# A change to a kernel

A Trainium2 kernel in raw Bass. Each change is traced through the code before it is run; then its result is given, and at the end why.

## The inputs

From the reference program:

~~~python
kernel_name = 'mk_sandwich_d1_jaxref_r4_061a62'
~~~

The reference program's inputs, by name, type and shape:

~~~text
L0_attn_hidden_states: float32 [2, 1024, 512]
L0_attn_w_qkv: float32 [512, 1536]
L0_attn_b_qkv: float32 [1536]
L0_attn_w_proj: float32 [512, 512]
L0_attn_b_proj: float32 [512]
L0_ffn_gate_w: float32 [8, 512]
L0_ffn_w1: float32 [8, 352, 512]
L0_ffn_w2: float32 [8, 512, 352]
L0_ffn_w3: float32 [8, 352, 512]
L0_ffn_sw1: float32 [352, 512]
L0_ffn_sw2: float32 [512, 352]
L0_ffn_sw3: float32 [352, 512]
L0_ffn_expert_bias: float32 [8]
~~~

## The kernel

This version passes the check below. Parts that the changes do not touch are left out, as marked.

~~~python
import math
from contextlib import ExitStack
import numpy as np
import concourse.bass as bass
from concourse import mybir
F32 = mybir.dt.float32
F32R = mybir.dt.float32r
BF16 = mybir.dt.bfloat16
U32 = mybir.dt.uint32
I32 = mybir.dt.int32
ALU = mybir.AluOpType
ACT = mybir.ActivationFunctionType
AXIS = mybir.AxisListType
P = 128
B, S, D = 2, 1024, 512
HEADS, HD = 16, 32
GROUPS = HEADS // 4
STEPS = B * GROUPS
DC = D // P
CH = 512
HALVES = S // CH
CHUNKS = B * HALVES
TT = CH // P
QT = S // P
HID = 352
MT = 3
MROWS = [128, 128, HID - 256]
E = 8
EPS = 1e-5
MASKED = -1e30
QMID = 256
def slopes():
    start = 2.0 ** (-2.0 ** (-(math.log2(HEADS) - 3)))
    return np.array([start * start ** i for i in range(HEADS)], np.float32)
def listed():
    e, n = np.arange(E), np.arange(8)
    return np.concatenate([e, TS + REGION * e, np.tile(TS * n, E),
                           (n[None, :] <= e[:, None]).reshape(-1), np.arange(TILES),
                           E ** np.arange(PACKED)]).astype(np.float32)
# ... lines 40 to 42 left out
    rel = np.where(c <= p, HD * (c - p), MASKED).astype(np.float32)
# ... lines 44 to 56 left out
    def __init__(self, sem, per_turn):
        self.sem, self.per_turn, self.n, self.base = sem, per_turn, 0, 0
    def turn(self, index):
        assert self.n in (0, self.per_turn), self.n
        self.base, self.n = index * self.per_turn, 0
    def start(self, base):
        self.base, self.n = base, 0
    def post(self, ins):
        ins.then_inc(self.sem, 1)
        self.n += 1
    @property
    def count(self):
        return self.base + self.n
    def link(self, eng, ins):
        self.post(ins)
        eng.wait_ge(self.sem, self.count)
SCORE_UNITS = [(pair, qc, j) for pair in range(2) for qc in range(2) for j in range(4 * qc + 4)]
MAX_UNITS = [(h, i) for h in range(4) for k in range(QT // 2) for i in (QT - 1 - k, QT // 2 - 1 - k)]
NS, NM = len(SCORE_UNITS), len(MAX_UNITS)
BATCHES = NS // 2
EARLY = 5
SHIFT_AHEAD = 3
MAX_PER_BATCH = [1, 2, 3, 3, 3, 3, 3, 3, 3, 3, 3, 2]
def spread_maxima():
    at = [[] for _ in range(STEPS * BATCHES)]
    for it in range(1, STEPS):
        end = it * BATCHES - SHIFT_AHEAD
        first, u, counts = end - BATCHES, 0, MAX_PER_BATCH
        if it == 1:
            n, u = end, EARLY
            first, counts = 0, [(NM - u + n - 1 - k) // n for k in range(n)]
        for g, count in zip(range(first, end), counts):
            at[g] += [(it, k) for k in range(u, u + count)]
            u += count
        assert u == NM
    return at
MAX_FROM = 12 - NM // DC
def max_in_a(g, d):
    n = (g - MAX_FROM) * DC + d
    return [n] if n >= 0 else []
def max_bank(u):
    return 2 * (u % 2)
def score_bank(v, e):
    return 3 + 2 * (v % 2) + e
VALUE_BANK = 7
INVERT_AT = 5
SHIFT_BANK, SHIFT_COLS = 2, slice(3 * P, 4 * P)
SHIFT_CLEAR = 1
MAX_AT = spread_maxima()
SHIFT_AT = {it * BATCHES - SHIFT_AHEAD: it for it in range(1, STEPS)}
PROJ_AT = [3, 4, 5, 6]
ROOTS_AT = [17, 22]
def group_of(v):
    pair, qc, _ = SCORE_UNITS[v]
    return 2 * pair + qc
GROUP_LAST = [max(v for v in range(NS) if group_of(v) == g) for g in range(4)]
GROUP_END = {v: g for g, v in enumerate(GROUP_LAST)}
TS = 256
TILES = (2 * B * S + E * (TS - 1)) // TS
REGION = TS + B * S
ROWS = E * REGION + TS
PACKED = 8
WORDS = -(-TILES // PACKED)
LISTED = 8 + E + 64 + 64 + TILES + PACKED
PLAN = [("proj", 1, 0), ("tr", 0, 0), ("tr", 0, 1), ("hilo", 0), ("proj", 1, 1), ("gate", 0),
# ... lines 122 to 135 left out
SEATED = [u for u in PLAN if u[0] in ("tr", "proj", "gate", "logits", "hid", "rank", "count")]
ROOTS = [(0, 0), (0, 1)] + [u[1:] for u in PLAN if u[0] == "root"]
SEATS = 4
RING = 4
G_PARTS = ((slice(0, P), slice(0, MT - 1)), (slice(0, MROWS[-1]), slice(MT - 1, MT)))
def slot(u):
    return SEATED.index(u) % SEATS
def bank(u):
    return 2 * slot(u)
def used(u):
    return SEATED.index(u) + 1
def freed(u):
    return SEATED.index(u) // SEATS + 1
def root_of(c, n):
    return ROOTS.index((c, n)) + 1
def tail_bank(c, t):
    return 4 * (c % 2) + t
A_CHAIN = 3
NORM_AT = 3
def build(nc, x_in, wqkv, bqk, bv, wp, bp, gate, fold, w1, w3, w2, sw1, sw3, sw2, eb,
          rel, pos, slp_in, ident_in, future_in, lists_in, upper_in, out):
    ctx = ExitStack()
    with ctx:
        def sem(name):
            return ctx.enter_context(nc.semaphore(name))
        def place(stack, name, shape, dt):
            return stack.enter_context(nc.sbuf_tensor(name, shape, dt))
        qk_d = nc.dram_tensor("qk_split", (STEPS, 2, 2, P, S), F32, kind="Internal").ap()
        v_d = nc.dram_tensor("v_rows", (CHUNKS, CH, D), F32, kind="Internal").ap()
        att_d = nc.dram_tensor("attended", (CHUNKS, GROUPS, P, CH), F32, kind="Internal").ap()
        x1_d = nc.dram_tensor("after_attention", (CHUNKS, P, TT, D), F32, kind="Internal").ap()
        xs_d = nc.dram_tensor("rows_by_expert", (ROWS, D), BF16, kind="Internal").ap()
        ro_d = nc.dram_tensor("results_by_tile", (TILES * TS, D), BF16, kind="Internal").ap()
        g_d = nc.dram_tensor("shared_hidden", (CHUNKS - 1, 2, P, MT, CH), F32, kind="Internal").ap()
        rec_d = nc.dram_tensor("one_over_sums", (STEPS, 4, S), F32, kind="Internal").ap()
        w13r = place(ctx, "w13r", [P, E, 2, DC, HID], BF16)
        w2r = place(ctx, "w2r", [P, E, MT, D], BF16)
        ident = place(ctx, "ident", [P, P], F32)
        identb = place(ctx, "identb", [P, P], BF16)
# ... lines 175 to 182 left out
        shift = place(ctx, "shift", [P, 4, QT], F32)
# ... lines 184 to 306 left out
        lower_e = lists[:, 80:144].rearrange("p (e f) -> p e f", f=8)
        eights = lists[:, 144 + TILES:144 + TILES + PACKED].rearrange("p (w j) -> p w j", w=1)
        number_s = lists[:, 144:144 + TILES].rearrange("p (s o) -> p s o", o=1)
        ps = ctx.enter_context(nc.psum_tensor("ps", [P, 8, 512], F32))
        wraw_third = [wraw[:, 0, :, :], wraw[:, 1, :, :], wraw_v[:, :, :]]
        ident_loaded = sem("ident_loaded")
        biases_in = sem("biases_in")
# ... lines 314 to 320 left out
        wraw_in = [sem(f"wraw_in{n}") for n in range(3)]
# ... lines 322 to 327 left out
        a_xn = sem("a_xn")
        a_tr = sem("a_tr")
        a_xhi = sem("a_xhi")
        a_xlo = sem("a_xlo")
        a_mm = sem("a_mm")
        a_hi = sem("a_hi")
        a_ev = sem("a_ev")
        qk_stored = [sem(f"qk_stored{n}") for n in range(4)]
        v_stored = [sem(f"v_stored{n}") for n in range(4)]
        b_tab = sem("b_tab")
        b_init = sem("b_init")
        b_rows_init = sem("b_rows_init")
        b_in = [[sem(f"b_in{n}{pair}") for pair in range(2)] for n in range(2)]
        b_vin = [sem(f"b_vin{n}") for n in range(2)]
        b_alibi = sem("b_alibi")
        b_kbias = sem("b_kbias")
        b_s1 = sem("b_s1")
        b_max = sem("b_max")
        b_shift = sem("b_shift")
        b_shT = sem("b_shT")
# ... lines 348 to 416 left out
        def wait_alone(eng, sem, value):
            eng.wait_ge(sem, value)
            eng.sem_inc(waited_alone, 1)
        @block.sync
        def _(sp):
            sp.dma_start(ident[:, :], ident_in).then_inc(ident_loaded, 16)
            wq = wqkv.rearrange("(d p) n -> p d n", p=P)
            x_chunks = x_in.rearrange("b (h t p) n -> (b h) p t n", h=HALVES, p=P)
            qk_chunks = qk_d.rearrange("(b g) t l p (h n) -> b h g t p l n", b=B, h=HALVES)
            def store_a(c, last):
                if not last:
                    wait_alone(sp, a_xn, c + 1)
                    sp.dma_start(x_a[:, :, :], x_chunks[c + 1]).then_inc(ax_in, 16)
                for g in range(12):
                    slot = g % 4
                    sp.wait_ge(a_ev, c * 12 + g + 1)
                    if g < 8:
                        sp.dma_start(qk_chunks[c // HALVES, c % HALVES, g % 4, g // 4],
                                     qk_out[:, slot, :, :].bitcast(F32)).then_inc(qk_stored[slot], 16)
                    else:
                        sp.dma_start(v_d[c, slot * P:(slot + 1) * P, :], v_out[:, slot, :]
                                     ).then_inc(v_stored[slot], 16)
            sp.dma_start(x_a[:, :, :], x_chunks[0]).then_inc(ax_in, 16)
            for third in range(3):
                sp.dma_start(wraw_third[third], wq[:, :, third * D:(third + 1) * D]
                             ).then_inc(wraw_in[third], 16)
            sp.dma_start(pos_b[:, :], pos).then_inc(b_tab, 16)
            sp.dma_start(slp[:, :, :], slp_in.rearrange("g p h -> p g h")).then_inc(b_tab, 16)
            sp.dma_start(bqk_a[:, :], bqk).then_inc(biases_in, 16)
            sp.dma_start(bv_a[:, :], bv).then_inc(biases_in, 16)
            v_steps = v_d.rearrange("(b c) (j p) (g d) -> b g p (c j) d", b=B, p=P, d=P)
            def load_values(it, pair):
                cols = slice(64 * pair, 64 * (pair + 1))
                sp.dma_start(v_st[it % 2][:, :, cols], v_steps[it // GROUPS, it % GROUPS, :, :, cols]
                             ).then_inc(b_vin[it % 2], 16)
            def load_pair(it, pair):
                if it >= 2:
                    sp.wait_ge(b_exp, 2 * ((it - 2) * NS + (pair + 1) * NS // 2))
                heads = slice(2 * pair, 2 * pair + 2)
                for t, dst, halves in ((0, q_st[it % 2], (0, 1, 0)), (1, k_st[it % 2], (0, 0, 1))):
                    for r, l in enumerate(halves):
                        sp.dma_start(dst[HD * r:HD * (r + 1), heads, :].bitcast(F32),
                                     qk_d[it, t, l, 64 * pair:64 * (pair + 1), :]
                                     .rearrange("(h d) n -> d h n", d=HD)).then_inc(b_in[it % 2][pair], 16)
                if it >= 2:
                    sp.wait_ge(b_pv, (it - 2) * NS + (pair + 1) * NS // 2)
                if it:
                    load_values(it, pair)
            def store_rows(it):
                rows = q_st[it % 2][:, :, :].bitcast(F32)
                sp.wait_ge(b_shhi, it + 1)
                sp.dma_start(rows[96:97, :, :].rearrange("p h (i n) -> p (h i) n", n=P),
                             shift_hi[:, :].bitcast(F32)).then_inc(b_rows, 16)
                sp.wait_ge(b_shlo, it + 1)
                sp.dma_start(rows[97:98, :, :].rearrange("p h (i n) -> p (h i) n", n=P),
                             shift_lo[:, :].bitcast(F32)).then_inc(b_rows, 16)
            def store_pair(it, pair):
                sp.wait_ge(b_raw, 4 * it + 2 * pair + 2)
                if pair == 0 and it:
                    sp.wait_ge(b_rec, it)
                for e in range(2):
                    row = 64 * pair + HD * e
                    sp.dma_start(sums[row:row + HD, :],
                                 raw[64 + HD * e:65 + HD * e, pair, :, :]
                                 .rearrange("p c (m n) -> p (c m) n", n=HD)).then_inc(sums_in[pair], 16)
                sp.dma_start(att_by_step(it)[64 * pair:64 * (pair + 1)], raw[0:64, pair, :, :]
                             ).then_inc(att_stored[pair], 16)
            def store_recips(it):
                sp.wait_ge(b_rec, it + 1)
                sp.dma_start(rec_d[it].rearrange("h (m n) -> (h m) n", n=HD), recips[:, :]
                             ).then_inc(recs_out, 16)
            def att_by_step(it):
                return att_d.rearrange("(b c) g p n -> b g p c n", c=HALVES)[it // GROUPS, it % GROUPS]
            with sp.Fori(0, CHUNKS - 1) as c:
                store_a(c, False)
            sp.wait_ge(w_lo_done, 3)
            sp.wait_ge(a_xn, CHUNKS)
            sp.wait_ge(a_tr, CHUNKS * DC)
            for s in range(4):
                sp.wait_ge(qk_stored[s], 16 * 2 * HALVES)
                sp.wait_ge(v_stored[s], 16 * HALVES)
            sp.dma_start(rel_b[:, :], rel).then_inc(b_tab, 16)
            load_pair(0, 0)
            load_pair(0, 1)
            store_a(CHUNKS - 1, True)
            store_rows(0)
            sp.wait_ge(a_mm, 12 * CHUNKS)
            load_values(0, 0)
            load_pair(1, 0)
            load_values(0, 1)
            load_pair(1, 1)
            load_pair(2, 0)
            store_pair(0, 0)
            store_rows(1)
            for s in range(4):
                sp.wait_ge(qk_stored[s], 16 * 2 * CHUNKS)
                sp.wait_ge(v_stored[s], 16 * CHUNKS)
            for it in range(1, STEPS - 2):
                load_pair(it + 1, 1)
                store_pair(it - 1, 1)
# ... lines 517 to 525 left out
            def load_rec(c, r):
                for h in range(4):
                    sp.dma_start(rec_c[HD * h:HD * (h + 1), :, :],
                                 rec_chunks[c // HALVES, c % HALVES, 2 * r:2 * r + 2, h, :]
                                 .partition_broadcast(HD)
                                 ).then_inc(c_rec, 16)
            def load_att(c):
                sp.dma_start(att_c[:, :, :], att_d[c].rearrange("g p n -> p g n")).then_inc(c_att, 16)
# ... lines 534 to 554 left out
            def heads_in(n):
                sp.wait_ge(c_proj, n)
                load_att(n)
                sp.wait_ge(c_mul, GROUPS * n)
                load_rec(n, 0)
            def recips_in(n):
                sp.wait_ge(c_mul, GROUPS * n + 2)
                load_rec(n, 1)
# ... lines 563 to 572 left out
            def residual_out(n):
                sp.wait_ge(c_x1, n + 1)
                sp.dma_start(x1_d[n], x_c[:, :, :]).then_inc(x1_stored, 16)
            def residual_in(n):
                sp.wait_ge(c_xn, n)
                sp.wait_ge(x1_stored, 16 * n)
                sp.dma_start(x_c[:, :, :], x_chunks[n]).then_inc(c_x, 16)
            def store_g(c):
                sp.wait_ge(c_glo, MT * (c + 1))
                for k, g in ((0, g_hi), (1, g_lo)):
                    for rows, tiles in G_PARTS:
                        sp.dma_start(g_d[c, k, rows, tiles, :], g[rows, tiles, :].bitcast(F32)
                                     ).then_inc(g_out, 16)
# ... lines 586 to 606 left out
            def tile_in(s):
                row = sp.value_load(tab_r[0:1, s:s + 1], min_val=0, max_val=ROWS - TS)
                if s >= 3:
                    sp.wait_ge(e_first, MT * (s - 2))
                sp.dma_start_transpose(xsT[:, s % 3, :, :], xs_d[bass.ds(row, TS), :]
                                       ).then_inc(xs_in[s % 3], 16)
            def load_g(c):
                for k, g in ((0, gin_hi[c]), (1, gin_lo[c])):
                    for rows, tiles in G_PARTS:
                        sp.dma_start(g[rows, tiles, :].bitcast(F32), g_d[c, k, rows, tiles, :]
                                     ).then_inc(g_in[c], 16)
            def load_x1(c):
                sp.dma_start(x1_t[c % 2][:, :, :], x1_d[c]).then_inc(f_x1[c % 2], 16)
            def store_y(c, h):
                sp.wait_ge(f_out[h], c + 1)
                sp.dma_start(out_chunks[c, :, 2 * h:2 * h + 2, :],
                             y_t[c % 2][:, 2 * h:2 * h + 2, :]).then_inc(y_stored[c % 2], 16)
# ... lines 624 to 645 left out
        def _(pool):
            pool.dma_start(future[:, :], future_in).then_inc(mask_in, 16)
            pool.dma_start(upper[:, :], upper_in).then_inc(upper_in_place, 16)
            pool.memset(ones_b[:, :], 1.0).then_inc(ones_set, 1)
            pool.memset(empty[:, :, :], 0.0).then_inc(ones_set, 1)
            pool.wait_ge(wraw_in[2], 16)
            for e in range(E):
                pool.dma_start(w13r[:, e, 0, :, :], w1[e].rearrange("(d p) n -> p d n", p=P)
                               ).then_inc(routed_in, 16)
                pool.dma_start(w13r[:, e, 1, :, :], w3[e].rearrange("(d p) n -> p d n", p=P)
                               ).then_inc(routed_in, 16)
                pool.dma_start(w2r[:, e, :, :], w2[e].rearrange("m p n -> p m n")
                               ).then_inc(routed_in, 16)
            pool.wait_ge(ones_set, 2)
            for e in range(E + 1):
                pool.dma_start(xs_d[REGION * e:REGION * e + TS, :].rearrange("(h p) n -> p h n", p=P),
                               empty[:, :, :].to_broadcast([P, TS // P, D])).then_inc(pads_in, 16)
            pool.wait_ge(b_tab, 48)
            pool.wait_ge(a_xn, CHUNKS)
            def alibi_table(it, h):
                if it or h >= 2:
                    wait_alone(pool, b_max, (it * 4 + h - 1) * QT)
                pool.tensor_scalar(alibi[h % 2][:, :], rel_b[:, :], slp[:, it % GROUPS, h:h + 1], None,
                                   ALU.mult).then_inc(b_alibi, 1)
            def tables(it):
                for h in range(2):
                    alibi_table(it, h)
                if it >= 2:
                    wait_alone(pool, b_exp, 2 * NS * (it - 1))
                for h in range(4):
                    last = pool.tensor_scalar(key_bias[it % 2][:, h, :], pos_b[:, 0:8],
                                              slp[:, it % GROUPS, h:h + 1], None, ALU.mult)
                last.then_inc(b_kbias, 1)
                for h in range(2, 4):
                    alibi_table(it, h)
            tables(0)
            pool.wait_ge(b_kbias, 1)
            pool.wait_ge(b_alibi, 4)
            pool.memset(k_st[0][96:98, :, :].bitcast(F32), 1.0).then_inc(b_rows_init, 1)
            pool.wait_ge(a_mm, 12 * CHUNKS)
            pool.wait_ge(b_rows_init, 1)
            pool.memset(ones[:, :], 1.0).then_inc(b_init, 1)
            tables(1)
            pool.wait_ge(b_kbias, 2)
            pool.wait_ge(b_alibi, 8)
            pool.memset(k_st[1][96:98, :, :].bitcast(F32), 1.0).then_inc(b_rows_init, 1)
            pool.wait_ge(b_rows_init, 2)
            for it in range(2, STEPS):
                tables(it)
            def normalise_heads(c):
                for g in range(GROUPS):
                    if g == 0:
                        wait_alone(pool, c_att, 16 * (c + 1))
                    if g % 2 == 0:
                        wait_alone(pool, c_rec, 16 * 4 * (2 * c + g // 2 + 1))
                    pool.tensor_tensor(att_c[:, g, :], att_c[:, g, :], rec_c[:, g % 2, :], ALU.mult
                                       ).then_inc(c_mul, 1)
# ... lines 703 to 745 left out
            def split_w(third):
                act.wait_ge(wraw_in[third], 16)
                act.copy(wqkv_hi[:, :, third * D:(third + 1) * D], wraw_third[third]
                         ).then_inc(w_hi_done, 1)
            def root_a(c):
                act.wait_ge(a_var, c + 1)
                act.activation(std_a[:, :], var_a[:, :], ACT.Sqrt).then_inc(a_std, 1)
            def high_a(c):
                for d in range(DC):
                    act.wait_ge(a_tr, c * DC + d + 1)
                    if d == 0 and not (isinstance(c, int) and c == 0):
                        act.wait_ge(a_mm, c * 12)
                    act.copy(xT_hi_a[:, d, :], ps[:, d, :]).then_inc(a_xhi, 1)
# ... lines 759 to 795 left out
            def shift_rows(it):
                act.wait_ge(b_shT, it + 1)
                if it:
                    act.wait_ge(b_rows, 32 * it)
                act.copy(shift_hi[:, :], ps[0:4 * QT, SHIFT_BANK, SHIFT_COLS]).then_inc(b_shhi, 1)
            def root(n):
                act.wait_ge(c_var, n)
                act.activation(std_c[:, :], var_c[:, :], ACT.Sqrt).then_inc(c_std, 1)
            def copy_out(it, g):
                act.wait_ge(b_pv, it * NS + GROUP_LAST[g] + 1)
                if g % 2 == 0 and it:
                    act.wait_ge(att_stored[g // 2], 16 * it)
                    act.wait_ge(sums_in[g // 2], 32 * it)
                act.copy(raw[:, g // 2, g % 2, :], ps[:, VALUE_BANK, :]).then_inc(b_raw, 1)
# ... lines 810 to 869 left out
            def expert_store(s):
                act.wait_ge(e_act, s + 1)
                act.wait_ge(e_dve, s + 1)
                act.dma_start(ro_d[TS * s:TS * (s + 1), :].rearrange("(h p) n -> p h n", p=P),
                              ro[:, s % 2, :, :]).then_inc(ro_out[s % 2], 16)
            def expert_out(s):
                act.wait_ge(e_down, 2 * s + 1)
                if s >= 2:
                    act.wait_ge(ro_out[s % 2], 16 * (s // 2))
                act.copy(ro[:, s % 2, 0, :], ps[:, 2 * s % 4, :]).then_inc(e_act, 1)
# ... lines 880 to 927 left out
        def _(dve):
            ca = Chain(a_chain, A_CHAIN)
            cc = Chain(c_chain, None)
            def norm_a(c):
                ca.turn(c)
                wait_alone(dve, ax_in, 16 * (c + 1))
                for t in range(TT):
                    last = dve.bn_stats(st_a[:, t, :], x_a[:, t, :])
                ca.post(last)
                wait_alone(dve, a_chain, ca.count)
                for t in range(TT):
                    last = dve.bn_aggr(mv_a[:, t, :], st_a[:, t, :])
                ca.link(dve, last)
                dve.tensor_scalar(var_a[:, :], mv_a[:, :, 1], EPS, None, ALU.add).then_inc(a_var, 1)
                dve.wait_ge(a_std, c + 1)
                ca.link(dve, dve.reciprocal(rstd_a[:, :], std_a[:, :]))
                for t in range(TT):
                    last = dve.tensor_scalar(xn_a[:, t, :], x_a[:, t, :], mv_a[:, t, 0:1],
                                             rstd_a[:, t:t + 1], ALU.subtract, ALU.mult)
                last.then_inc(a_xn, 1)
            def low_a(c):
                for d in range(DC):
                    dve.wait_ge(a_xhi, c * DC + d + 1)
                    dve.tensor_tensor(xT_lo_a[:, d, :], ps[:, d, :], xT_hi_a[:, d, :],
                                      ALU.subtract).then_inc(a_xlo, 1)
            def split_w(third):
                dve.wait_ge(w_hi_done, third + 1)
                dve.tensor_tensor(wqkv_lo[:, :, third * D:(third + 1) * D], wraw_third[third],
                                  wqkv_hi[:, :, third * D:(third + 1) * D], ALU.subtract
                                  ).then_inc(w_lo_done, 1)
            def row_max(it, u):
                h, i = MAX_UNITS[u]
                width = P * (i + 1)
                if u % QT == 0:
                    dve.wait_ge(b_alibi, it * 4 + h + 1)
                if u == 0 and it:
                    dve.wait_ge(b_shift, it)
                wait_alone(dve, b_s1, it * NM + u + 1)
                scores = ps[:, max_bank(u):max_bank(u) + 2, :].rearrange("p a b -> p (a b)")[:, 0:width]
                dve.tensor_tensor_reduce(
                    scores, scores,
                    alibi[h % 2][:, S - width:S], 1.0, -3e38, ALU.add, ALU.max,
                    rowmax[:, h, i:i + 1]).then_inc(b_max, 1)
            def shifts(it):
                dve.wait_ge(b_max, it * NM + NM)
                if it:
                    dve.wait_ge(b_shT, it)
                for h in range(4):
                    last = dve.scalar_tensor_tensor(
                        out=shift[:, h, :], in0=pos_b[:, 8:16], scalar=slp[:, it % GROUPS, h:h + 1],
                        in1=rowmax[:, h, :], op0=ALU.mult, op1=ALU.subtract)
                last.then_inc(b_shift, 1)
            def shift_low(it):
                dve.wait_ge(b_shhi, it + 1)
                dve.tensor_tensor(shift_lo[:, :], ps[0:4 * QT, SHIFT_BANK, SHIFT_COLS], shift_hi[:, :],
                                  ALU.subtract).then_inc(b_shlo, 1)
            def product_out(c, g):
                slot = g % 4
                if g < 8:
                    dve.wait_ge(a_hi, c * 8 + g + 1)
                    dve.scalar_tensor_tensor(
                        out=qk_out[:, slot, 1, :], in0=ps[:, 4 + slot, :],
                        scalar=bqk_a[:, g:g + 1], in1=qk_out[:, slot, 0, :],
                        op0=ALU.add, op1=ALU.subtract).then_inc(a_ev, 1)
                else:
                    dve.wait_ge(a_mm, c * 12 + g + 1)
                    dve.tensor_tensor(v_out[:, slot, :], ps[:, 4 + slot, :], bv_a[:, :],
                                      ALU.add).then_inc(a_ev, 1)
            def dve_a(c):
                for g in range(12):
                    product_out(c, g)
                    if g == NORM_AT:
                        norm_a(c + 1)
                low_a(c + 1)
                for slot in range(4):
                    dve.wait_ge(v_stored[slot], 16 * (c + 1))
            def last_dve_a(c):
                for g in range(12):
                    for d in range(DC):
                        for u in max_in_a(g, d):
                            if u == 0:
                                dve.wait_ge(b_tab, 48)
                            row_max(0, u)
                        if d == 1 and g:
                            product_out(c, g - 1)
                product_out(c, 11)
            norm_a(0)
            split_w(0)
            low_a(0)
            for third in range(1, 3):
                split_w(third)
            with dve.Fori(0, CHUNKS - 1) as c:
                dve_a(c)
            last_dve_a(CHUNKS - 1)
            def invert_sums(it):
                for pair in range(2):
                    dve.wait_ge(sums_in[pair], 32 * (it + 1))
                if it:
                    dve.wait_ge(recs_out, 16 * it)
                dve.reciprocal(recips[:, :], sums[:, :]).then_inc(b_rec, 1)
            shifts(0)
            shift_low(0)
            for u in range(EARLY):
                row_max(1, u)
            for g in range((STEPS - 1) * BATCHES):
# ... lines 1033 to 1040 left out
            def split_low(k):
                dve.wait_ge(c_shi, k + 1)
                dve.tensor_tensor(s13_lo[:, k, :, :], s13_raw[k][:, :, :], s13_hi[:, k, :, :],
                                  ALU.subtract).then_inc(c_slo, 1)
            def gathered():
                wait_alone(dve, c_chain, cc.count)
                for t in range(TT):
                    last = dve.bn_aggr(mv_c[:, t, :], st_c[:, t, :])
                cc.link(dve, last)
                dve.tensor_scalar(var_c[:, :], mv_c[:, :, 1], EPS, None, ALU.add).then_inc(c_var, 1)
            def inverted(n):
                dve.wait_ge(c_std, n)
                cc.link(dve, dve.reciprocal(rstd_c[:, :], std_c[:, :]))
            def normed(t, dst, src):
                return dve.tensor_scalar(dst, src, mv_c[:, t, 0:1], rstd_c[:, t:t + 1],
                                         ALU.subtract, ALU.mult)
# ... lines 1057 to 1244 left out
            def expert_out(s):
                dve.wait_ge(e_down, 2 * s + 2)
                if s >= 2:
                    dve.wait_ge(ro_out[s % 2], 16 * (s // 2))
                dve.tensor_copy(ro[:, s % 2, 1, :], ps[:, (2 * s + 1) % 4, :]).then_inc(e_dve, 1)
# ... lines 1250 to 1308 left out
        def _(pe):
            def split_product(dst, terms, start=True, stop=True):
                for n, (lhsT, rhs) in enumerate(terms):
                    last = pe.matmul(dst, lhsT, rhs, start=start and n == 0,
                                     stop=stop and n == len(terms) - 1)
                return last
            def max_scores(it, u):
                h, i = MAX_UNITS[u]
                width = P * (i + 1)
                if u in (0, NM // 2):
                    pe.wait_ge(b_in[it % 2][u // (NM // 2)], 6 * 16 * (it // 2 + 1))
                if u == SHIFT_CLEAR and it:
                    pe.wait_ge(b_shlo, it)
                if it * NM + u >= 2:
                    pe.wait_ge(b_max, it * NM + u - 1)
                for c in range(0, width, 512):
                    w = min(512, width - c)
                    last = pe.matmul(ps[:, max_bank(u) + c // 512, 0:w],
                                     q_st[it % 2][0:96, h, i * P:(i + 1) * P],
                                     k_st[it % 2][0:96, h, c:c + w], start=True, stop=True)
                last.then_inc(b_s1, 1)
            def transposes_a(c):
                pe.wait_ge(a_xn, c + 1)
                for d in range(DC):
                    for t in range(TT):
                        last = pe.transpose(ps[:, d, t * P:(t + 1) * P],
                                            xn_a[:, t, d * P:(d + 1) * P], ident[:, :])
                    last.then_inc(a_tr, 1)
            def pe_a(c, first, last):
                for g in range(12):
                    if g == 8 and not last:
                        transposes_a(c + 1)
                    if g % 4 == 0 and first:
                        pe.wait_ge(w_lo_done, g // 4 + 1)
                    if not (isinstance(c, int) and c == 0 and g < 4):
                        pe.wait_ge(a_ev, c * 12 + g - 3)
                    for d in range(DC):
                        if g == 0:
                            pe.wait_ge(a_xlo, c * DC + d + 1)
                        if g < 8:
                            hi, lo = (w[:, d, g * P:(g + 1) * P] for w in (wqkv_hi, wqkv_lo))
                            terms = [(hi, xT_hi_a[:, d, :]), (hi, xT_lo_a[:, d, :]),
                                     (lo, xT_hi_a[:, d, :])]
                        else:
                            t = g - 8
                            hi, lo = (w[:, d, t * P:(t + 1) * P] for w in (xT_hi_a, xT_lo_a))
                            terms = [(hi, wqkv_hi[:, d, 2 * D:]), (hi, wqkv_lo[:, d, 2 * D:]),
                                     (lo, wqkv_hi[:, d, 2 * D:])]
                        product = split_product(ps[:, 4 + g % 4, :], terms, start=d == 0,
                                                stop=d == DC - 1)
                        if d == DC - 1:
                            product.then_inc(a_mm, 1)
                        for u in max_in_a(g, d) if last else ():
                            max_scores(0, u)
            pe.wait_ge(ident_loaded, 16)
            transposes_a(0)
            pe_a(0, True, False)
            with pe.Fori(1, CHUNKS - 1) as c:
# ... lines 1367 to 1371 left out
            def scores_of(it, v):
                pair, qc, j = SCORE_UNITS[v]
                q0 = max(P * j, CH * qc)
                width = CH * (qc + 1) - q0
                for e in range(2):
                    h = 2 * pair + e
                    if it * NS + v >= 2:
                        pe.wait_ge(b_exp, (it * NS + v) * 2 + e - 3)
                    last = pe.matmul(ps[:, score_bank(v, e), 0:width],
                                     k_st[it % 2][0:98, h, j * P:(j + 1) * P],
                                     q_st[it % 2][0:98, h, q0:q0 + width], start=True, stop=P * j != q0)
                    if P * j != q0:
                        last.then_inc(b_st, 1)
                if P * j == q0:
                    for e in range(2):
                        pe.matmul(ps[:, score_bank(v, e), 0:P], identb[:, :], future[:, :],
                                  start=False, stop=True).then_inc(b_st, 1)
            def values_of(it, v):
                pair, qc, j = SCORE_UNITS[v]
                g = group_of(v)
                q0 = max(P * j, CH * qc)
                width = CH * (qc + 1) - q0
                if j == 0 and 4 * it + g:
                    pe.wait_ge(b_raw, 4 * it + g)
                for e in range(2):
                    pe.wait_ge(b_exp, (it * NS + v) * 2 + e + 1)
                    h = 2 * pair + e
                    for row, lhsT in ((HD * e, v_st[it % 2][:, j, HD * h:HD * (h + 1)]),
                                      (64 + HD * e, ones[:, :])):
                        last = pe.matmul(ps[row:row + HD, VALUE_BANK, q0 - CH * qc:CH], lhsT,
                                         probs[:, v % 4, e, 0:width], start=j == 0,
                                         stop=j == 4 * qc + 3, tile_position=(0, row))
                last.then_inc(b_pv, 1)
            def project_first(t):
                if t == 0:
                    pe.wait_ge(c_wp, 32)
                    pe.wait_ge(c_mul, GROUPS)
                    pe.wait_ge(b_max, STEPS * NM)
                    pe.wait_ge(b_shlo, STEPS)
                if t == 3:
# ... lines 1412 to 1416 left out
                if t == TT - 1:
                    pe.wait_ge(p_proj, TT)
                    pe.sem_inc(c_proj, 1)
            def transpose_shifts(it):
                pe.wait_ge(b_shift, it + 1)
                pe.transpose(ps[0:4 * QT, SHIFT_BANK, SHIFT_COLS], shift[:, :, :].rearrange("p h i -> p (h i)"),
                             ident[:, :]).then_inc(b_shT, 1)
            def pe_batch(g):
                it, b = divmod(g, BATCHES)
                units = MAX_AT[g]
                if it == STEPS - 1 and b in PROJ_AT:
                    project_first(PROJ_AT.index(b))
                for at in units[0:1]:
                    max_scores(*at)
                if b == 0:
                    pe.wait_ge(b_rows, 32 * (it + 1))
                    pe.wait_ge(b_rows_init, min(it + 1, 2))
                scores_of(it, 2 * b)
                for at in units[1:2]:
                    max_scores(*at)
                scores_of(it, 2 * b + 1)
                if g in SHIFT_AT:
                    transpose_shifts(SHIFT_AT[g])
                for at in units[2:]:
                    max_scores(*at)
                if b == 1:
                    pe.wait_ge(b_vin[it % 2], 32 * (it // 2 + 1))
                    pe.wait_ge(b_init, 1)
                if g:
                    of, last = divmod(g - 1, BATCHES)
                    for v in (2 * last, 2 * last + 1):
                        values_of(of, v)
            transpose_shifts(0)
            for u in range(EARLY):
                max_scores(1, u)
            for g in range(STEPS * BATCHES):
# ... lines 1453 to 1476 left out
            def add_routed(c):
                pe.wait_ge(f_rows[c % 2], 16 * 2 * TT * (c // 2 + 1))
                for t in range(TT):
                    for k in range(2):
                        last = pe.matmul(ps[:, tail_bank(c, t), :], identb[:, :],
                                         res_t[c % 2][:, k, t, :], start=False, stop=k == 1)
                    last.then_inc(f_sum, 1)
# ... lines 1484 to 1605 left out
def kernel(**inputs):
    import concourse.bacc as _bacc
    from concourse.bass_utils import run_bass_kernel_spmd as _run
    get = {k: np.asarray(v) for k, v in inputs.items()}
    pad = MT * P - HID
    def columns(w):
        return np.ascontiguousarray(np.swapaxes(w, -1, -2))
    def rows_padded(w):
        w = columns(w)
        w = np.pad(w, [(0, 0)] * (w.ndim - 2) + [(0, pad), (0, 0)])
        return w.reshape(*w.shape[:-2], MT, P, D)
    b_qkv = get["L0_attn_b_qkv"]
    arrays = {
# ... lines 1619 to 1626 left out
        "fold": np.tile(np.eye(HD, E, dtype=np.float32), (P // HD, 1)),
# ... lines 1628 to 1638 left out
    args = [nc.dram_tensor(f"in_{k}", v.shape, mybir.dt.from_np(v.dtype), kind="ExternalInput").ap()
            for k, v in arrays.items()]
    args.append(nc.dram_tensor("y", (B, S, D), F32, kind="ExternalOutput").ap())
# ... lines 1642 to 1645 left out
~~~

## The check

Each version is built for the chip and then run in the instruction-level simulator with its race detector on. The run must end, and the outputs must be finite and agree with the reference within bounds. A version can fail by a data race, a semaphore race, a deadlock, NaN or inf, wrong values, a read of memory that it has not written, or a refusal by the build. The simulator fills memory that was never written with NaN and refuses most reads of bytes that still belong to an earlier tile.

## Change 1, to the kernel above

~~~diff
--- before.py
+++ after.py
@@ -90,10 +90,10 @@
             u += count
         assert u == NM
     return at
-MAX_FROM = 12 - NM // DC
 def max_in_a(g, d):
-    n = (g - MAX_FROM) * DC + d
-    return [n] if n >= 0 else []
+    slots, n = 11 * DC, g * DC + d
+    return [u for u in range(NM) if u * slots // NM == n]
+FIRST_SHIFT = (11, 2)
 def max_bank(u):
     return 2 * (u % 2)
 def score_bank(v, e):
@@ -105,6 +105,7 @@
 MAX_AT = spread_maxima()
 SHIFT_AT = {it * BATCHES - SHIFT_AHEAD: it for it in range(1, STEPS)}
 PROJ_AT = [3, 4, 5, 6]
+WEIGHTS_AT = {3: (0, 1), 4: (2, 3), 5: (4, 5), 6: (6, 7)}
 ROOTS_AT = [17, 22]
 def group_of(v):
     pair, qc, _ = SCORE_UNITS[v]
@@ -168,6 +169,10 @@
         ro_d = nc.dram_tensor("results_by_tile", (TILES * TS, D), BF16, kind="Internal").ap()
         g_d = nc.dram_tensor("shared_hidden", (CHUNKS - 1, 2, P, MT, CH), F32, kind="Internal").ap()
         rec_d = nc.dram_tensor("one_over_sums", (STEPS, 4, S), F32, kind="Internal").ap()
+        with ExitStack() as first:
+            q_first = place(first, "q_first", [P, 2, 4, S], F32R)
+            k_first = place(first, "k_first", [P, 2, 4, S], F32R)
+            v_first = place(first, "v_first", [P, QT, P], F32)
         w13r = place(ctx, "w13r", [P, E, 2, DC, HID], BF16)
         w2r = place(ctx, "w2r", [P, E, MT, D], BF16)
         ident = place(ctx, "ident", [P, P], F32)
@@ -307,6 +312,12 @@
         lower_e = lists[:, 80:144].rearrange("p (e f) -> p e f", f=8)
         eights = lists[:, 144 + TILES:144 + TILES + PACKED].rearrange("p (w j) -> p w j", w=1)
         number_s = lists[:, 144:144 + TILES].rearrange("p (s o) -> p s o", o=1)
+        def q_of(it):
+            return q_first[:, it, :, :] if it < 2 else q_st[it % 2][:, :, :]
+        def k_of(it):
+            return k_first[:, it, :, :] if it < 2 else k_st[it % 2][:, :, :]
+        def v_of(it):
+            return v_st[it % 2] if it else v_first
         ps = ctx.enter_context(nc.psum_tensor("ps", [P, 8, 512], F32))
         wraw_third = [wraw[:, 0, :, :], wraw[:, 1, :, :], wraw_v[:, :, :]]
         ident_loaded = sem("ident_loaded")
@@ -423,12 +434,16 @@
             wq = wqkv.rearrange("(d p) n -> p d n", p=P)
             x_chunks = x_in.rearrange("b (h t p) n -> (b h) p t n", h=HALVES, p=P)
             qk_chunks = qk_d.rearrange("(b g) t l p (h n) -> b h g t p l n", b=B, h=HALVES)
-            def store_a(c, last):
+            def store_a(c, last, loads=None):
                 if not last:
                     wait_alone(sp, a_xn, c + 1)
                     sp.dma_start(x_a[:, :, :], x_chunks[c + 1]).then_inc(ax_in, 16)
                 for g in range(12):
                     slot = g % 4
+                    if loads:
+                        loads(g)
+                    if last and g == 11:
+                        store_rows(0)
                     sp.wait_ge(a_ev, c * 12 + g + 1)
                     if g < 8:
                         sp.dma_start(qk_chunks[c // HALVES, c % HALVES, g % 4, g // 4],
@@ -447,23 +462,37 @@
             v_steps = v_d.rearrange("(b c) (j p) (g d) -> b g p (c j) d", b=B, p=P, d=P)
             def load_values(it, pair):
                 cols = slice(64 * pair, 64 * (pair + 1))
-                sp.dma_start(v_st[it % 2][:, :, cols], v_steps[it // GROUPS, it % GROUPS, :, :, cols]
+                sp.dma_start(v_of(it)[:, :, cols], v_steps[it // GROUPS, it % GROUPS, :, :, cols]
                              ).then_inc(b_vin[it % 2], 16)
+            def load_heads(it, pair, n):
+                t, r = divmod(n, 3)
+                l = ((0, 1, 0), (0, 0, 1))[t][r]
+                dst = (q_of, k_of)[t](it)
+                sp.dma_start(dst[HD * r:HD * (r + 1), 2 * pair:2 * pair + 2, :].bitcast(F32),
+                             qk_d[it, t, l, 64 * pair:64 * (pair + 1), :]
+                             .rearrange("(h d) n -> d h n", d=HD)).then_inc(b_in[it % 2][pair], 16)
             def load_pair(it, pair):
-                if it >= 2:
+                if it >= 4:
                     sp.wait_ge(b_exp, 2 * ((it - 2) * NS + (pair + 1) * NS // 2))
-                heads = slice(2 * pair, 2 * pair + 2)
-                for t, dst, halves in ((0, q_st[it % 2], (0, 1, 0)), (1, k_st[it % 2], (0, 0, 1))):
-                    for r, l in enumerate(halves):
-                        sp.dma_start(dst[HD * r:HD * (r + 1), heads, :].bitcast(F32),
-                                     qk_d[it, t, l, 64 * pair:64 * (pair + 1), :]
-                                     .rearrange("(h d) n -> d h n", d=HD)).then_inc(b_in[it % 2][pair], 16)
-                if it >= 2:
+                for n in range(6):
+                    load_heads(it, pair, n)
+                if it >= 3:
                     sp.wait_ge(b_pv, (it - 2) * NS + (pair + 1) * NS // 2)
-                if it:
-                    load_values(it, pair)
+                load_values(it, pair)
+            def first_loads(it):
+                def loads(g):
+                    if it == 0 and g == 1:
+                        for s in range(4):
+                            sp.wait_ge(qk_stored[s], 16 * 2 * HALVES)
+                            sp.wait_ge(v_stored[s], 16 * HALVES)
+                    if it and g in (0, 1):
+                        load_values(0, g)
+                    turns = {0: (), 1: (0, 1)} if it == 0 else {}
+                    for n in turns.get(g, (g,)):
+                        load_heads(it, n // 6, n % 6)
+                return loads
             def store_rows(it):
-                rows = q_st[it % 2][:, :, :].bitcast(F32)
+                rows = q_of(it).bitcast(F32)
                 sp.wait_ge(b_shhi, it + 1)
                 sp.dma_start(rows[96:97, :, :].rearrange("p h (i n) -> p (h i) n", n=P),
                              shift_hi[:, :].bitcast(F32)).then_inc(b_rows, 16)
@@ -487,30 +516,21 @@
                              ).then_inc(recs_out, 16)
             def att_by_step(it):
                 return att_d.rearrange("(b c) g p n -> b g p c n", c=HALVES)[it // GROUPS, it % GROUPS]
-            with sp.Fori(0, CHUNKS - 1) as c:
+            with sp.Fori(0, CHUNKS - 2) as c:
                 store_a(c, False)
             sp.wait_ge(w_lo_done, 3)
-            sp.wait_ge(a_xn, CHUNKS)
-            sp.wait_ge(a_tr, CHUNKS * DC)
+            sp.dma_start(rel_b[:, :], rel).then_inc(b_tab, 16)
+            store_a(CHUNKS - 2, False, first_loads(0))
+            store_a(CHUNKS - 1, True, first_loads(1))
+            sp.wait_ge(a_mm, 12 * CHUNKS)
             for s in range(4):
-                sp.wait_ge(qk_stored[s], 16 * 2 * HALVES)
-                sp.wait_ge(v_stored[s], 16 * HALVES)
-            sp.dma_start(rel_b[:, :], rel).then_inc(b_tab, 16)
-            load_pair(0, 0)
-            load_pair(0, 1)
-            store_a(CHUNKS - 1, True)
-            store_rows(0)
-            sp.wait_ge(a_mm, 12 * CHUNKS)
-            load_values(0, 0)
-            load_pair(1, 0)
-            load_values(0, 1)
-            load_pair(1, 1)
+                sp.wait_ge(qk_stored[s], 16 * 2 * CHUNKS)
+                sp.wait_ge(v_stored[s], 16 * CHUNKS)
+            load_values(1, 0)
+            load_values(1, 1)
             load_pair(2, 0)
             store_pair(0, 0)
             store_rows(1)
-            for s in range(4):
-                sp.wait_ge(qk_stored[s], 16 * 2 * CHUNKS)
-                sp.wait_ge(v_stored[s], 16 * CHUNKS)
             for it in range(1, STEPS - 2):
                 load_pair(it + 1, 1)
                 store_pair(it - 1, 1)
@@ -648,8 +668,7 @@
             pool.dma_start(upper[:, :], upper_in).then_inc(upper_in_place, 16)
             pool.memset(ones_b[:, :], 1.0).then_inc(ones_set, 1)
             pool.memset(empty[:, :, :], 0.0).then_inc(ones_set, 1)
-            pool.wait_ge(wraw_in[2], 16)
-            for e in range(E):
+            def routed_weights(e):
                 pool.dma_start(w13r[:, e, 0, :, :], w1[e].rearrange("(d p) n -> p d n", p=P)
                                ).then_inc(routed_in, 16)
                 pool.dma_start(w13r[:, e, 1, :, :], w3[e].rearrange("(d p) n -> p d n", p=P)
@@ -657,6 +676,9 @@
                 pool.dma_start(w2r[:, e, :, :], w2[e].rearrange("m p n -> p m n")
                                ).then_inc(routed_in, 16)
             pool.wait_ge(ones_set, 2)
+            pool.memset(k_first[96:98, :, :, :].bitcast(F32), 1.0).then_inc(b_rows_init, 1)
+            pool.wait_ge(b_rows_init, 1)
+            pool.wait_ge(wraw_in[2], 16)
             for e in range(E + 1):
                 pool.dma_start(xs_d[REGION * e:REGION * e + TS, :].rearrange("(h p) n -> p h n", p=P),
                                empty[:, :, :].to_broadcast([P, TS // P, D])).then_inc(pads_in, 16)
@@ -681,17 +703,21 @@
             tables(0)
             pool.wait_ge(b_kbias, 1)
             pool.wait_ge(b_alibi, 4)
+            pool.wait_ge(a_mm, 12 * CHUNKS)
+            pool.memset(ones[:, :], 1.0).then_inc(b_init, 1)
+            pool.wait_ge(b_init, 1)
             pool.memset(k_st[0][96:98, :, :].bitcast(F32), 1.0).then_inc(b_rows_init, 1)
-            pool.wait_ge(a_mm, 12 * CHUNKS)
-            pool.wait_ge(b_rows_init, 1)
-            pool.memset(ones[:, :], 1.0).then_inc(b_init, 1)
+            pool.wait_ge(b_rows_init, 2)
             tables(1)
             pool.wait_ge(b_kbias, 2)
             pool.wait_ge(b_alibi, 8)
             pool.memset(k_st[1][96:98, :, :].bitcast(F32), 1.0).then_inc(b_rows_init, 1)
-            pool.wait_ge(b_rows_init, 2)
+            pool.wait_ge(b_rows_init, 3)
             for it in range(2, STEPS):
                 tables(it)
+                if it in WEIGHTS_AT:
+                    for e in WEIGHTS_AT[it]:
+                        routed_weights(e)
             def normalise_heads(c):
                 for g in range(GROUPS):
                     if g == 0:
@@ -1010,6 +1036,9 @@
                             row_max(0, u)
                         if d == 1 and g:
                             product_out(c, g - 1)
+                        if (g, d) == (11, 0):
+                            shifts(0)
+                shift_low(0)
                 product_out(c, 11)
             norm_a(0)
             split_w(0)
@@ -1025,8 +1054,6 @@
                 if it:
                     dve.wait_ge(recs_out, 16 * it)
                 dve.reciprocal(recips[:, :], sums[:, :]).then_inc(b_rec, 1)
-            shifts(0)
-            shift_low(0)
             for u in range(EARLY):
                 row_max(1, u)
             for g in range((STEPS - 1) * BATCHES):
@@ -1324,9 +1351,13 @@
                 for c in range(0, width, 512):
                     w = min(512, width - c)
                     last = pe.matmul(ps[:, max_bank(u) + c // 512, 0:w],
-                                     q_st[it % 2][0:96, h, i * P:(i + 1) * P],
-                                     k_st[it % 2][0:96, h, c:c + w], start=True, stop=True)
+                                     q_of(it)[0:96, h, i * P:(i + 1) * P],
+                                     k_of(it)[0:96, h, c:c + w], start=True, stop=True)
                 last.then_inc(b_s1, 1)
+            def transpose_shifts(it):
+                pe.wait_ge(b_shift, it + 1)
+                pe.transpose(ps[0:4 * QT, SHIFT_BANK, SHIFT_COLS], shift[:, :, :].rearrange("p h i -> p (h i)"),
+                             ident[:, :]).then_inc(b_shT, 1)
             def transposes_a(c):
                 pe.wait_ge(a_xn, c + 1)
                 for d in range(DC):
@@ -1360,6 +1391,8 @@
                             product.then_inc(a_mm, 1)
                         for u in max_in_a(g, d) if last else ():
                             max_scores(0, u)
+                        if last and (g, d) == FIRST_SHIFT:
+                            transpose_shifts(0)
             pe.wait_ge(ident_loaded, 16)
             transposes_a(0)
             pe_a(0, True, False)
@@ -1378,8 +1411,8 @@
                     if it * NS + v >= 2:
                         pe.wait_ge(b_exp, (it * NS + v) * 2 + e - 3)
                     last = pe.matmul(ps[:, score_bank(v, e), 0:width],
-                                     k_st[it % 2][0:98, h, j * P:(j + 1) * P],
-                                     q_st[it % 2][0:98, h, q0:q0 + width], start=True, stop=P * j != q0)
+                                     k_of(it)[0:98, h, j * P:(j + 1) * P],
+                                     q_of(it)[0:98, h, q0:q0 + width], start=True, stop=P * j != q0)
                     if P * j != q0:
                         last.then_inc(b_st, 1)
                 if P * j == q0:
@@ -1396,7 +1429,7 @@
                 for e in range(2):
                     pe.wait_ge(b_exp, (it * NS + v) * 2 + e + 1)
                     h = 2 * pair + e
-                    for row, lhsT in ((HD * e, v_st[it % 2][:, j, HD * h:HD * (h + 1)]),
+                    for row, lhsT in ((HD * e, v_of(it)[:, j, HD * h:HD * (h + 1)]),
                                       (64 + HD * e, ones[:, :])):
                         last = pe.matmul(ps[row:row + HD, VALUE_BANK, q0 - CH * qc:CH], lhsT,
                                          probs[:, v % 4, e, 0:width], start=j == 0,
@@ -1417,10 +1450,6 @@
                 if t == TT - 1:
                     pe.wait_ge(p_proj, TT)
                     pe.sem_inc(c_proj, 1)
-            def transpose_shifts(it):
-                pe.wait_ge(b_shift, it + 1)
-                pe.transpose(ps[0:4 * QT, SHIFT_BANK, SHIFT_COLS], shift[:, :, :].rearrange("p h i -> p (h i)"),
-                             ident[:, :]).then_inc(b_shT, 1)
             def pe_batch(g):
                 it, b = divmod(g, BATCHES)
                 units = MAX_AT[g]
@@ -1430,7 +1459,7 @@
                     max_scores(*at)
                 if b == 0:
                     pe.wait_ge(b_rows, 32 * (it + 1))
-                    pe.wait_ge(b_rows_init, min(it + 1, 2))
+                    pe.wait_ge(b_rows_init, max(1, min(it, 3)))
                 scores_of(it, 2 * b)
                 for at in units[1:2]:
                     max_scores(*at)
@@ -1446,7 +1475,6 @@
                     of, last = divmod(g - 1, BATCHES)
                     for v in (2 * last, 2 * last + 1):
                         values_of(of, v)
-            transpose_shifts(0)
             for u in range(EARLY):
                 max_scores(1, u)
             for g in range(STEPS * BATCHES):
~~~

### Trace

1. Hunks in diff order.
 - `max_in_a` spreads the step-0 maxima over 44 slots; `FIRST_SHIFT = (11, 2)`; PSUM banks 0-2.
 - `WEIGHTS_AT` names the steps at which expert weights load.
 - `q_first`, `k_first`, `v_first` are placed in a nested stack that closes before `w13r`, `w2r`.
 - `q_of`, `k_of`, `v_of` select buffers: q and k use the new ones for steps 0 and 1, v for step 0.
 - sync: `store_a` takes `loads`; `load_pair` conditions move to 4 and 3; `first_loads`; `rel_b` loads earlier; the `a_xn` and `a_tr` waits go. Semaphores `b_in`, `b_vin`, `b_rows`.
 - pool: a `k_first` memset, three `b_rows_init` increments, weights moved into the table loop.
 - vector: `shifts(0)` at (11, 0), `shift_low(0)` before the last product.
 - tensor: operands via `q_of`, `k_of`, `v_of`; `transpose_shifts(0)` inside `pe_a`; a new `b_rows_init` threshold.

2. Space and overlay. `q_first` is 2·4·1024·4 = 32768 bytes a partition, `k_first` the same, `v_first` 8·128·4 = 4096: 69632. `w13r` is 8·2·4·352·2 = 45056 and `w2r` 8·3·512·2 = 24576: also 69632. If the closed stack's space is reused at once, the overlay is exact and nothing grows.

3. Can a weight load overwrite a live first buffer? The first is at it = 3, after `wait_alone(pool, b_exp, 2 * NS * (it - 1))`, which is 4·NS: every exponential of steps 0 and 1. Those follow the score matmuls reading `q_first` and `k_first`. The step-0 value matmuls end at g = 12, ahead of the last step-1 scores on the tensor queue, and the Trainium skill's TensorE page has matmuls complete in program order. The overlay holds.

4. Are `b_in` counts right? `first_loads(0)` gives nothing at g = 0, n = 0 and 1 at g = 1, then n = g up to 11: twelve DMAs, six a pair, 96 each. `first_loads(1)` issues n = g, twelve. `max_scores` waits for `6 * 16 * (it // 2 + 1)` = 96 at it = 0 and 1. The totals agree.

5. Does `first_loads(0)` read rows not yet stored? At chunk 2, g = 1, sync waits for `qk_stored[s]` at 64 and `v_stored[s]` at 32, chunks 0 and 1. Slot 0 also has chunk 2's g = 0 store in flight. Could that store's increments make up the 64? It was issued after `a_ev` 25, which needs slot 0 of `qk_out` rewritten; the scalar engine's reuse wait would be in `act_a`, which is left out. Slots 1 to 3 have nothing extra in flight. No fault is established by the printed lines.

6. `k_first[96:98]` is set to 1.0 under count 1, `k_st[0]` under 2, `k_st[1]` under 3. `max(1, min(it, 3))` gives 1, 1, 2, 3 for it = 0 to 3. Each step waits for its own buffer.

7. `load_pair` reuse: `q_st[0]` is first filled at it = 2, so b_exp is first needed at 4; `v_st[1]` is used at it = 1, so b_pv is first needed at 3, and `if it >= 3` has it. `v_st[0]` is new at 2. All follow the `a_mm` wait. These close.

8. `rel_b` now loads after only `w_lo_done` 3, without `a_xn` CHUNKS and `a_tr`. Its placement is among the left-out lines, so any sharing with `x_a` or `xn_a` cannot be judged.

9. The new maxima schedule by hand. NM = 32, slots = 44. u = 0: 0, so (g, d) = (0, 0). u = 1: 44 // 32 = 1, so (0, 1). u = 2: 88 // 32 = 2, so (0, 2). u = 16: 22, so (5, 2). u = 31: 1364 // 32 = 42, so (10, 2). All 32 are placed, so `shifts(0)` at (11, 0) comes after the last row maximum. In the earlier version u = 0 fell at g = 12 − 8 = 4.

10. Are banks 0-3 free at g = 0 of the last chunk? `transposes_a(3)` wrote `ps[:, d, ...]` for d = 0 to 3, issued at g = 8 of chunk 2. The readers are the scalar engine's `act.copy(xT_hi_a[:, d, :], ps[:, d, :])` and the vector engine's `dve.tensor_tensor(xT_lo_a[:, d, :], ps[:, d, :], xT_hi_a[:, d, :], ...)`, which posts `a_xlo`. In `pe_a(3)` the tensor engine waits, inside the d loop, for `a_xlo, c * DC + d + 1`: 13 at d = 0, 14 at d = 1, 15, 16. So after d = 0 only bank 0 is known to be read.

11. `max_scores(0, 0)` follows at once. `MAX_UNITS[0]` is (0, 7), width 1024, `max_bank(0)` = 0, so its two matmuls write banks 0 and 1 in full. Bank 1 still holds the transposed d = 1 columns, whose last read is announced by `a_xlo` 14. Does another wait cover it?
 - `b_in[0][0]` at 96: sync issued those loads in chunk 2 at g = 1 to 5, before chunk 2's later `a_ev` values, so before `low_a(3)`.
 - `b_max`: guarded by `it * NM + u >= 2`, so skipped for u = 0 and 1.
 - `a_ev` at 36 + 0 − 3 = 33: `low_a(c + 1)` runs after all twelve products, past 36.
 - `b_shlo`: only for nonzero it.
 None reaches `a_xlo` 14.

12. u = 1 at (0, 1): (0, 3), width 512, bank 2, after `a_xlo` 14 only; bank 2 needs 15. Same exposure. u = 2 waits for `b_max` 1, and `row_max(0, 0)` follows `low_a(3)` on the vector queue, so from there the order holds.

13. Consequence: a tensor write to bank 1 has no order with the scalar and vector reads of bank 1. The skill's PSUM page says the hardware does not arbitrate such a pair on one bank and quadrant. It can also replace the d = 1 input before it is split.

14. Remaining: `store_rows(0)` before `a_ev` 48 needs `b_shhi` and `b_shlo`. The vector engine posts `b_shlo` before product 11, and the transpose at (11, 2) needs only `b_shift`. Where the scalar engine calls `shift_rows(0)` is left out; no cycle shows.

15. Weighing: the overlay, counts and row initialisation hold. The bank 1 and bank 2 writes at the start of the last chunk are unordered on every schedule and come before the shift and weight changes take effect. A data race in PSUM is expected to be reported first; wrong values would be its secondary effect.

Verdict before the run: it fails with a data race (chance of passing: 4 in 100).

### Result

The version failed with a data race.

~~~text
PsumBankConflict: PSUM bank conflict (core 0): PE WRITE(ps) and the earlier Activation READ(ps) both use PSUM bank 1, partitions 0-31, and nothing orders them: the earlier instruction is Activation instruction #46 and engine PE is only synchronized with Activation instructions through #45.
Prior Instruction I-1628 : ACT TensorCopy wait:S[a_tr]>=R[Activation_tmp_1625] out=[dt.float32r@xT_hi_a_set+512:[[2048, 128], [1, 512]]] in=[dt.float32@ps_set+512:[[4096, 128], [1, 512]]]  update:S[a_xhi]++1
Current Instruction I-5752 :  PE Matmult out=[dt.float32@ps_set+512:[[4096, 128], [1, 512]]] in=[dt.float32r@k_first_set+512:[[8192, 96], [1, 512]], dt.float32r@q_first_set+896:[[8192, 96], [1, 128]]] start_tensor_calc=True stop_tensor_calc=True tile_size=(128, 128) tile_position=(0, 0)  update:S[b_s1]++1
~~~

## Trying a fix

Step 11 found it: Activation #46 is the `high_a` read of bank 1, I-5752 is `max_scores(0, 0)`. The last chunk must await all four `a_xlo` counts. Separately, `b_vin[0]` is shared by the loads of `v_first` and of `load_pair(2, 0)`; a sync wait for the 32 from `v_first` is added between them.

~~~diff
--- before.py
+++ after.py
@@ -529,4 +529,5 @@
             load_values(1, 0)
             load_values(1, 1)
+            sp.wait_ge(b_vin[0], 32)
             load_pair(2, 0)
             store_pair(0, 0)
@@ -1376,5 +1377,5 @@
                     for d in range(DC):
                         if g == 0:
-                            pe.wait_ge(a_xlo, c * DC + d + 1)
+                            pe.wait_ge(a_xlo, c * DC + (DC if last else d + 1))
                         if g < 8:
                             hi, lo = (w[:, d, g * P:(g + 1) * P] for w in (wqkv_hi, wqkv_lo))
~~~

`a_xlo` 16 follows every read of banks 0 to 3, and `low_a(3)` needs nothing from the last `pe_a`, so no cycle arises. The `b_vin[0]` wait counts two loads already issued and orders the third increment after them. No space changes. What remains is unseen overlays, chiefly `rel_b` and the shift rows, and the scalar engine's calls; success is more likely than not. Chance of passing: 72 in 100.

The patched version passed the check.

The pass shows that both edits together are accepted; neither was tested alone, no run reported a race on `b_vin[0]`, and the patched version was not run on a chip. The fault is cured with more order than needed: "must await all four" overstates it, as u = 0 needs `a_xlo` 14 and u = 1 needs 15. The last chunk gives up the overlap of its d = 0 to 2 products with the later splits. Forecast remarks on overlays rest on left-out lines.

## Why change 1 failed

The deciding rule is that engines sharing a PSUM bank and quadrant must be ordered. The Trainium skill's PSUM page says the hardware does not arbitrate, raises an error and gives colliding readers mostly wrong data, so a run on a chip can end with that error and wrong data if the accesses overlap. Before the change, `MAX_FROM` = 12 − 8 = 4 put u = 0 at (4, 0), after all four `a_xlo` waits.

The trace in hindsight. The forecast of a data race was right. Steps 10 and 11 decided it and hold.

Step 12's second exposure, u = 1 writing bank 2 at (0, 1), follows from the code but the message does not name it. In the patched version it is closed by the same wait as the first.

Step 7 judged the buffers and not the semaphore. `v_st[0]` is indeed new at it = 2, but `b_vin[0]` is shared with the loads of `v_first`. The old `b_pv` wait had also kept the third load behind the tensor engine's wait for 32. No run showed a fault in this.

Steps 5, 8 and 14 rested on left-out lines. The patch leaves the early `rel_b` load, the `first_loads` waits and the `store_rows(0)` order as the change wrote them, and the whole passed the check. The left-out lines that would explain this are still unseen. Step 2's sums are right, and the failing version was built, since the message comes from its run.

To carry over. When matmuls are moved earlier into a loop that waits for PSUM banks one by one, list every bank the moved write touches and check that the semaphore value already waited for at that trip covers each bank's last reader. When a buffer's reuse wait is dropped, check also what that wait ordered on the semaphore.
